# Row-contiguous order for the first two block rows: stream numbering, load order, scalar and tensor schedules, host packing

A Trainium2 kernel in raw Bass, reviewed for correctness before it was run.

## The reference

~~~python
import numpy as np
import jax
import jax.numpy as jnp
def _softmax(x, axis=-1):
    return jax.nn.softmax(x, axis=axis)
def _gelu(x):
    return jax.nn.gelu(x, approximate=True)
def _silu(x):
    return jax.nn.silu(x)
def _sigmoid(x):
    return jax.nn.sigmoid(x)
def _layernorm(x, axis=-1, eps=1e-05):
    m = jnp.mean(x, axis=axis, keepdims=True)
    v = jnp.var(x, axis=axis, keepdims=True)
    return (x - m) / jnp.sqrt(v + eps)
def _scatter_add(tgt, idx, src, axis=0):
    return tgt.at[idx].add(src)
def _segment_sum(src, seg, n):
    return jax.ops.segment_sum(src, seg, n)
kernel_name = 'mk_adj_resnorm_d1_adj_r2_6f2131'
def setup_inputs(seed: int=0):
    np.random.seed(seed)
    _w = jnp.asarray
    def _rec_inputs():
        import jax
        import jax.numpy as jnp
        _gk = jax.random.key(seed)
        x = 0.5 + 0.2887 * jax.random.normal(jax.random.fold_in(_gk, 1), (4096, 256), jnp.float32)
        _a = jax.random.bernoulli(jax.random.fold_in(_gk, 2), 0.00195312, (4096, 4096))
        _a = jnp.logical_or(_a, jnp.eye(4096, dtype=bool))
        _af = _a.astype(jnp.float32)
        _af = _af * jax.random.uniform(jax.random.fold_in(_gk, 3), (4096, 4096), jnp.float32, 0.05, 1)
        adj = _af
        return (x, adj)
    x, adj = _rec_inputs()
    def _L0_gnn_setup():
        import jax, jax.numpy as jnp
        import numpy as np
        N = 4096
        IN_C = 256
        OUT_C = 256
        key = jax.random.key(seed)
        k1, k2, k3 = jax.random.split(key, 3)
        adj_matrix = jax.random.uniform(k1, (N, N), dtype=jnp.float32)
        x = jax.random.uniform(k2, (N, IN_C), dtype=jnp.float32)
        weight = jax.random.uniform(k3, (IN_C, OUT_C), dtype=jnp.float32) / 4 - 0.125
        return {'x': x, 'adj_matrix': adj_matrix, 'weight': weight}
    _L0_gnn_all = _L0_gnn_setup()
    _L0_gnn_in = {k: v for k, v in _L0_gnn_all.items() if k in ('weight',)}
    del _L0_gnn_all
    return {'x': x, 'adj': adj, 'L0_gnn_weight': _L0_gnn_in['weight']}
def reference(x, adj, L0_gnn_weight):
    import jax
    import jax.numpy as jnp
    def _L0_gnn_ref(x, adj_matrix, weight):
        import jax, jax.numpy as jnp
        import numpy as np
        N = 4096
        IN_C = 256
        OUT_C = 256
        n = adj_matrix.shape[0]
        deg = jnp.sum(adj_matrix, axis=1)
        dinv = (deg + 1.0) ** (-0.5)
        aug = dinv[:, None] * (adj_matrix + jnp.eye(n, dtype=adj_matrix.dtype)) * dinv[None, :]
        return jax.nn.relu(aug @ x @ weight)
    x = _layernorm(x + _L0_gnn_ref(x, adj, L0_gnn_weight), axis=-1)
    return x
_drawn_inputs = setup_inputs
def setup_inputs(seed=0):
    import zlib
    import numpy as np
    out = dict(_drawn_inputs(seed))
    spreads = {}
    factors = {}
    for name, (base, spread) in spreads.items():
        noise = np.random.default_rng([zlib.crc32(name.encode()), seed]).standard_normal(out[name].shape)
        drawn = base * np.exp(spread * noise) if base else spread * noise
        out[name] = jnp.asarray(drawn.astype(out[name].dtype))
    for name, factor in factors.items():
        out[name] = (out[name] * factor).astype(out[name].dtype)
    return out
~~~

## The kernel before

This version passed the check below.

~~~python
import concourse.bass as bass
from concourse import mybir
from contextlib import ExitStack
P = 128
N = 4096
C = 256
CT = C // P
R = 512
T = R // P
B = N // R
BLK = T * R
HALF = BLK // 2
EPS = 1e-5
RAW_SLOTS = 4
SPLIT_SLOTS = 2
NAT_SLOTS = 3
XT_SLOTS = 2
X_SLOTS = 5
EARLY = 3
def low(k):
    return max(k + 1, 2)
def start(k):
    return sum(low(r) for r in range(k))
def upper(k):
    return sum(B - low(r) for r in range(k))
def place(k, j):
    return k + 2 * j if k < 2 else start(k) + j
BY_VECTOR = [upper(2) - 1, upper(3) + 1, upper(3) + 3]
PHASE1 = start(B)
TOTAL = B * B
ORDER = [3, 6, 2, 5, 1, 4, 0]
def schedule():
    rows = [(k, [(place(k, j), j) for j in range(low(k))]) for k in range(B)]
    n = PHASE1
    for k in ORDER:
        rows.append((k, [(n + i, low(k) + i) for i in range(B - low(k))]))
        n += B - low(k)
    return rows
def nat_turns(k):
    left, slots = B - 1 - k, k - 1 if k > EARLY else k + 1
    turns = [left // slots + (i < left % slots) for i in range(slots)]
    return turns + [0] * (k + 1 - slots)
def build(nc, at, nat, xt, w, x, out):
    f32 = mybir.dt.float32
    f32r = mybir.dt.float32r
    ALU = mybir.AluOpType
    ACT = mybir.ActivationFunctionType
    AX = mybir.AxisListType
    ctx = ExitStack()
    with ctx:
        def sb(name, shape, dt=f32):
            return ctx.enter_context(nc.sbuf_tensor(name, shape, dt))
        def bank(name):
            return ctx.enter_context(nc.psum_tensor(name, [P, 512], f32))
        def sem(name):
            return ctx.enter_context(nc.semaphore(name))
        raw = sb("raw", [P, RAW_SLOTS * BLK])
        hi = sb("hi", [P, SPLIT_SLOTS * BLK], f32r)
        lo = sb("lo", [P, SPLIT_SLOTS * BLK], f32r)
        hi_f = hi[:, :].bitcast(f32)
        natx = sb("natx", [P, NAT_SLOTS * BLK])
        y = sb("y", [P, N // P, 2, C], f32r)
        y_f = y[:, :, :, :].bitcast(f32)
        xw = sb("xw", [P, N // P, C])
        colsum = sb("colsum", [P, BLK])
        folded = sb("folded", [P, R])
        xts = sb("xts", [P, XT_SLOTS, CT, R])
        ws = sb("ws", [P, CT, C])
        ones = sb("ones", [P, 1])
        ident = sb("ident", [P, P])
        natsum = sb("natsum", [P, B, T, B])
        natdeg = sb("natdeg", [P, T])
        deg = sb("deg", [P, T])
        root = sb("root", [P, 2, T])
        inv = sb("inv", [P, T])
        tmp = sb("tmp", [P, T])
        dinv = sb("dinv", [P, N // P])
        stats = sb("stats", [P, 2, T, 6])
        moments = sb("moments", [P, 2, T, 2])
        var = sb("var", [P, 2, T])
        rstd = sb("rstd", [P, T])
        zbanks = [[bank(f"z{s}{c}") for c in range(CT)] for s in range(2)]
        side = [bank(f"side{h}") for h in range(2)]
        deg_bank = bank("degsum")
        w_loaded = sem("w_loaded")
        xt_loaded = [sem(f"xt_loaded{s}") for s in range(XT_SLOTS)]
        raw_loaded = [sem(f"raw_loaded{s}") for s in range(RAW_SLOTS)]
        nat_loaded = [sem(f"nat_loaded{s}") for s in range(NAT_SLOTS)]
        x_loaded = [sem(f"x_loaded{s}") for s in range(X_SLOTS)]
        stored = [sem(f"stored{s}") for s in range(X_SLOTS)]
        raw_ready = sem("raw_ready")
        ident_zero = sem("ident_zero")
        ident_ready = sem("ident_ready")
        consts = sem("consts")
        xw_done = sem("xw_done")
        xw_copied = sem("xw_copied")
        diag_ready = sem("diag_ready")
        hi_ready = sem("hi_ready")
        lo_ready = sem("lo_ready")
        halves_used = sem("halves_used")
        summed = sem("summed")
        fold_done = sem("fold_done")
        nat_summed = sem("nat_summed")
        nat_summed_v = sem("nat_summed_v")
        deg_summed = sem("deg_summed")
        var_ready = sem("var_ready")
        root_ready = sem("root_ready")
        dinv_ready = sem("dinv_ready")
        yhi_ready = sem("yhi_ready")
        y_ready = sem("y_ready")
        z_copied = sem("z_copied")
        z_added = sem("z_added")
        turned = sem("turned")
        relu_done = sem("relu_done")
        normed = sem("normed")
        step = sem("step")
        DIAG = [place(k, k) for k in range(B)]
        ROWS = schedule()
        FINISH = [B - 1] + ORDER
        LAST = [ROWS[B - 1 + e][1][-1][0] for e in range(B)]
        SUMMED = {place(k, j): start(k) - k + max(j, 1) for k in range(B) for j in range(low(k))}
        def raw_at(n, a=0, size=BLK):
            return raw[:, bass.ds((n % RAW_SLOTS) * BLK + a, size)]
        def split_at(tensor, n, a=0, size=BLK):
            return tensor[:, bass.ds((n % SPLIT_SLOTS) * BLK + a, size)]
        def zt(k):
            return xw[:, k * T:(k + 1) * T, :].rearrange("p t c -> p (t c)").rearrange(
                "p (c r) -> p c r", c=CT)
        def xslot(e):
            s = e % X_SLOTS
            return natx[:, s * T * C:(s + 1) * T * C].rearrange("p (t c) -> p t c", c=C)
        def relu_slot(e):
            return xts[:, e % XT_SLOTS, :, :].rearrange("p c r -> p (c r)").rearrange(
                "p (t c) -> p t c", c=C)
        def sweep(eng, start, stop, body):
            if stop - start >= 3:
                with eng.Fori(start, stop) as n:
                    body(n)
            else:
                for n in range(start, stop):
                    body(n)
        block = ctx.enter_context(nc.Block())
        @block.sync
        def _(sp):
            sp.dma_start(ws[:, :, :], w).then_inc(w_loaded, 16)
            def load_xt(b):
                if b >= XT_SLOTS:
                    sp.wait_ge(xw_done, 2 * (b - XT_SLOTS) + 2)
                sp.dma_start(xts[:, b % XT_SLOTS, :, :], xt[b]).then_inc(xt_loaded[b % XT_SLOTS], 16)
            def load_raw(n):
                if n >= RAW_SLOTS:
                    sp.wait_ge(lo_ready, 2 * (n - RAW_SLOTS) + 2)
                    if n - RAW_SLOTS < start(EARLY):
                        sp.wait_ge(summed, SUMMED[n - RAW_SLOTS])
                sp.dma_start(raw_at(n), at[n]).then_inc(raw_loaded[n % RAW_SLOTS], 16)
            def load_nat(m):
                if m >= NAT_SLOTS:
                    former = m - NAT_SLOTS
                    vector = sum(v <= former for v in BY_VECTOR)
                    if former in BY_VECTOR:
                        sp.wait_ge(nat_summed_v, vector)
                    else:
                        sp.wait_ge(nat_summed, former - vector + 1)
                s = m % NAT_SLOTS
                sp.dma_start(natx[:, s * BLK:(s + 1) * BLK], nat[m]).then_inc(nat_loaded[s], 16)
            load_xt(0)
            load_xt(1)
            for k in range(B):
                if k == 0:
                    for n in range(3):
                        load_raw(n)
                        load_xt(n + XT_SLOTS)
                    for i in range(B - low(0)):
                        load_nat(i)
                        if i + 3 + XT_SLOTS < B:
                            load_xt(i + 3 + XT_SLOTS)
                elif k < EARLY:
                    for n in range(start(k) + (k == 1), start(k + 1)):
                        load_raw(n)
                    for i in range(B - low(k)):
                        load_nat(upper(k) + i)
                else:
                    m = upper(k)
                    for j, turns in enumerate(nat_turns(k)):
                        load_raw(start(k) + j)
                        for _ in range(turns):
                            load_nat(m)
                            m += 1
            sp.wait_ge(nat_summed, upper(B) - len(BY_VECTOR))
            def load_x(e):
                if e >= X_SLOTS:
                    sp.wait_ge(stored[e % X_SLOTS], 16 * (e // X_SLOTS))
                sp.dma_start(xslot(e), x[FINISH[e]]).then_inc(x_loaded[e % X_SLOTS], 16)
            def store(e):
                sp.wait_ge(normed, T * (e + 1))
                sp.dma_start(out[FINISH[e]], xslot(e)).then_inc(stored[e % X_SLOTS], 16)
            for e in range(X_SLOTS):
                load_x(e)
            n = PHASE1
            for e in range(B):
                stop = min(TOTAL, LAST[e] + RAW_SLOTS + 5)
                for i in range(n, stop):
                    load_raw(i)
                n = max(n, stop)
                store(e)
                if e + X_SLOTS < B:
                    load_x(e + X_SLOTS)
            for s in range(X_SLOTS):
                sp.wait_ge(stored[s], 16 * len(range(s, B, X_SLOTS)))
        @block.gpsimd
        def _(pool):
            nc.gpsimd.memset(ident[:, :], 0.0).then_inc(ident_zero, 1)
            pool.wait_ge(ident_zero, 1)
            nc.gpsimd.affine_select(out=ident[:, :], in_=ident[:, :], compare_op=ALU.not_equal, fill=1.0,
                                    base=0, pattern=[[-1, P]], channel_multiplier=1).then_inc(ident_ready, 1)
            with pool.Fori(0, TOTAL // RAW_SLOTS) as i:
                for s in range(RAW_SLOTS):
                    pool.wait_ge(raw_loaded[s], 16 * (i + 1))
                    pool.sem_inc(raw_ready, 1)
        @block.scalar
        def _(act):
            def round_hi(n):
                act.wait_ge(raw_ready, n + 1)
                for h in range(2):
                    if not isinstance(n, int) or n >= SPLIT_SLOTS:
                        act.wait_ge(halves_used, 2 * (n - SPLIT_SLOTS) + h + 1)
                    nc.scalar.activation(split_at(hi, n, h * HALF, HALF), raw_at(n, h * HALF, HALF),
                                         ACT.Copy).then_inc(hi_ready, 1)
            def round_diag(k):
                act.wait_ge(diag_ready, k + 1)
                round_hi(DIAG[k])
            def sum_nat(k, i):
                m = upper(k) + i
                if m in BY_VECTOR:
                    return
                s = m % NAT_SLOTS
                act.wait_ge(nat_loaded[s], 16 * (m // NAT_SLOTS + 1))
                if m == 0:
                    act.wait_ge(consts, 1)
                for t in range(T):
                    a = natx[:, s * BLK + t * R:s * BLK + (t + 1) * R]
                    last = nc.scalar.activation(a, a, ACT.Copy, accum_out=natsum[:, k, t, i:i + 1])
                last.then_inc(nat_summed, 1)
            def copy_xw(b):
                for h in range(2):
                    act.wait_ge(xw_done, 2 * b + h + 1)
                    nc.scalar.activation(xw[:, b * T + 2 * h:b * T + 2 * h + 2, :], side[h][:, :],
                                         ACT.Copy).then_inc(xw_copied, 1)
            def take_root(i, src):
                act.wait_ge(var_ready, i + 1)
                nc.scalar.activation(root[:, i % 2, :], src, ACT.Sqrt).then_inc(root_ready, 1)
            def hi_of_y(k):
                act.wait_ge(dinv_ready, k + 1)
                for t in range(k * T, (k + 1) * T):
                    nc.scalar.activation(y[:, t, 0, :], xw[:, t, :], ACT.Copy,
                                         scale=dinv[:, t:t + 1]).then_inc(yhi_ready, 1)
            def copy_z(k):
                act.wait_ge(halves_used, 2 * place(k, low(k) - 1) + 2)
                act.wait_ge(y_ready, k + 1)
                for c in range(CT):
                    last = nc.scalar.activation(zt(k)[:, c, :], zbanks[k % 2][c][:, :], ACT.Copy)
                last.then_inc(z_copied, 1)
            def relu(e):
                k = FINISH[e]
                if e >= XT_SLOTS:
                    act.wait_ge(var_ready, B + e - XT_SLOTS + 1)
                for t in range(T):
                    act.wait_ge(turned, T * e + t // 2 * 2 + 2)
                    nc.scalar.activation(relu_slot(e)[:, t, :], side[t // 2][:, t % 2 * C:(t % 2 + 1) * C],
                                         ACT.Relu, scale=dinv[:, k * T + t:k * T + t + 1]).then_inc(relu_done, 1)
            for k in range(B):
                n0 = start(k)
                if k == 0:
                    for b in range(4):
                        copy_xw(b)
                    for i in range(B - low(0)):
                        sum_nat(0, i)
                        if i + 4 < B:
                            copy_xw(i + 4)
                elif k == 1:
                    for i in range(B - low(1)):
                        sum_nat(1, i)
                        if i == 3:
                            round_hi(2)
                elif k == 2:
                    round_hi(n0)
                    copy_z(0)
                    for i in range(2, B - low(2)):
                        sum_nat(2, i)
                    round_hi(n0 + 1)
                else:
                    i = 0
                    for j, turns in enumerate(nat_turns(k)[:k]):
                        if turns or j < 2:
                            round_hi(n0 + j)
                            first = j + 1
                        if k == EARLY and j == 0:
                            copy_z(1)
                        if j == 1:
                            copy_z(k - 1)
                        for _ in range(turns):
                            sum_nat(k, i)
                            i += 1
                    sweep(act, n0 + first, n0 + k, round_hi)
                take_root(k, deg[:, :])
                hi_of_y(k)
                if k == 1:
                    sum_nat(2, 0)
                    sum_nat(2, 1)
                round_diag(k)
                if k == 0:
                    round_hi(1)
            n = PHASE1
            for busy in sorted({PHASE1, *(n + 2 for n in LAST), *(n + 4 for n in LAST)}):
                sweep(act, n, min(busy + 1, TOTAL), round_hi)
                n = busy + 1
                if busy == PHASE1:
                    copy_z(B - 1)
                for e in range(B):
                    if busy == LAST[e] + 4:
                        take_root(B + e, var[:, e % 2, :])
                    if busy == LAST[e] + 2:
                        relu(e)
        @block.vector
        def _(dve):
            chain = [0]
            def link(instruction):
                chain[0] += 1
                instruction.then_inc(step, 1)
                dve.wait_ge(step, chain[0])
            nc.vector.memset(ones[:, :], 1.0)
            nc.vector.memset(natsum[:, :, :, :], 0.0).then_inc(consts, 1)
            def add_identity(k):
                n = DIAG[k]
                dve.wait_ge(raw_ready, n + 1)
                if k == 0:
                    dve.wait_ge(ident_ready, 1)
                s = n % RAW_SLOTS * BLK
                a = raw[:, s:s + (T - 1) * (R + P)].rearrange("p (u c) -> p u c", u=T - 1)[:, :, 0:P]
                b = raw[:, s + (T - 1) * (R + P):s + BLK]
                nc.vector.tensor_tensor(a, a, ident[:, :].unsqueeze(1).broadcast_to([P, T - 1, P]), ALU.add)
                nc.vector.tensor_tensor(b, b, ident[:, :], ALU.add).then_inc(diag_ready, 1)
                dve.wait_ge(diag_ready, k + 1)
            def sum_first(k):
                if k < 2:
                    add_identity(k)
                dve.wait_ge(raw_ready, place(k, 1) + 1)
                nc.vector.tensor_tensor(colsum[:, :], raw_at(place(k, 0)), raw_at(place(k, 1)),
                                        ALU.add).then_inc(summed, 1)
            def sum_next(k):
                def body(n):
                    dve.wait_ge(raw_ready, n + 1)
                    dve.wait_ge(summed, n - k - 1)
                    nc.vector.tensor_tensor(colsum[:, :], colsum[:, :], raw_at(n), ALU.add).then_inc(summed, 1)
                return body
            def sum_nat(k, i):
                m = upper(k) + i
                s = m % NAT_SLOTS
                dve.wait_ge(nat_loaded[s], 16 * (m // NAT_SLOTS + 1))
                nc.vector.tensor_reduce(natsum[:, k, :, i],
                                        natx[:, s * BLK:(s + 1) * BLK].rearrange("p (t r) -> p t r", t=T),
                                        AX.X, ALU.add).then_inc(nat_summed_v, 1)
            def fold(k):
                dve.wait_ge(summed, SUMMED[place(k, low(k) - 1)])
                link(nc.vector.tensor_tensor(colsum[:, 0:HALF], colsum[:, 0:HALF], colsum[:, HALF:BLK], ALU.add))
                if k:
                    dve.wait_ge(deg_summed, k)
                nc.vector.tensor_tensor(folded[:, :], colsum[:, 0:R], colsum[:, R:2 * R],
                                        ALU.add).then_inc(fold_done, 1)
            def take_half(n, h):
                dve.wait_ge(hi_ready, 2 * n + h + 1)
                nc.vector.tensor_tensor(split_at(lo, n, h * HALF, HALF), raw_at(n, h * HALF, HALF),
                                        split_at(hi_f, n, h * HALF, HALF), ALU.subtract).then_inc(lo_ready, 1)
            def take_lo(n):
                take_half(n, 0)
                take_half(n, 1)
            def refine(i, d, result):
                dve.wait_ge(root_ready, i + 1)
                dve.wait_ge(var_ready, i + 1)
                link(nc.vector.reciprocal(inv[:, :], root[:, i % 2, :]))
                link(nc.vector.scalar_tensor_tensor(out=tmp[:, :], in0=inv[:, :], scalar=-0.5, in1=inv[:, :],
                                                    op0=ALU.mult, op1=ALU.mult))
                link(nc.vector.tensor_tensor(tmp[:, :], tmp[:, :], d, ALU.mult))
                return nc.vector.scalar_tensor_tensor(out=result, in0=tmp[:, :], scalar=1.5, in1=inv[:, :],
                                                      op0=ALU.add, op1=ALU.mult)
            def scale_factors(k):
                dve.wait_ge(nat_summed, upper(k + 1) - sum(v < upper(k + 1) for v in BY_VECTOR))
                if k in (1, 3):
                    dve.wait_ge(nat_summed_v, sum(v < upper(k + 1) for v in BY_VECTOR))
                link(nc.vector.tensor_reduce(natdeg[:, :], natsum[:, k, :, :], AX.X, ALU.add))
                dve.wait_ge(deg_summed, k + 1)
                nc.vector.tensor_tensor(deg[:, :], deg_bank[:, 0:T], natdeg[:, :], ALU.add).then_inc(var_ready, 1)
                refine(k, deg[:, :], dinv[:, k * T:(k + 1) * T]).then_inc(dinv_ready, 1)
            def lo_of_y(k):
                dve.wait_ge(dinv_ready, k + 1)
                for t in range(k * T, (k + 1) * T):
                    dve.wait_ge(yhi_ready, t + 1)
                    last = nc.vector.scalar_tensor_tensor(out=y[:, t, 1, :], in0=xw[:, t, :],
                                                          scalar=dinv[:, t:t + 1], in1=y_f[:, t, 0, :],
                                                          op0=ALU.mult, op1=ALU.subtract)
                last.then_inc(y_ready, 1)
            def add_z(e):
                g = B - 1 + e
                a = zt(FINISH[e])
                dve.wait_ge(halves_used, 2 * LAST[e] + 2)
                dve.wait_ge(z_copied, FINISH[e] + 1)
                for c in range(CT):
                    last = nc.vector.tensor_tensor(a[:, c, :], a[:, c, :], zbanks[g % 2][c][:, :], ALU.add)
                last.then_inc(z_added, 1)
            def residual(e, tiles):
                xe = xslot(e)
                dve.wait_ge(x_loaded[e % X_SLOTS], 16 * (e // X_SLOTS + 1))
                for t in tiles:
                    dve.wait_ge(relu_done, T * e + t + 1)
                    last = nc.vector.tensor_tensor(xe[:, t, :], xe[:, t, :], relu_slot(e)[:, t, :], ALU.add)
                link(last)
                for t in tiles:
                    last = nc.vector.bn_stats(stats[:, e % 2, t, :], xe[:, t, :])
                link(last)
                for t in tiles:
                    last = nc.vector.bn_aggr(moments[:, e % 2, t, :], stats[:, e % 2, t, :])
                link(last)
                if T - 1 in tiles:
                    nc.vector.tensor_scalar(var[:, e % 2, :], moments[:, e % 2, :, 1], EPS, None, ALU.add).then_inc(var_ready, 1)
            def normalise(e):
                xe = xslot(e)
                link(refine(B + e, var[:, e % 2, :], rstd[:, :]))
                for t in range(T):
                    nc.vector.tensor_scalar(xe[:, t, :], xe[:, t, :], moments[:, e % 2, t, 0:1], rstd[:, t:t + 1],
                                            ALU.subtract, ALU.mult).then_inc(normed, 1)
            for k in range(B):
                n0 = start(k)
                if k < 2:
                    sum_first(k)
                    fold(k)
                    if k:
                        take_lo(2)
                        sum_nat(1, B - low(1) - 1)
                elif k == 2:
                    sum_first(2)
                    take_lo(n0)
                    add_identity(2)
                    sum_next(2)(n0 + 2)
                    fold(2)
                    take_lo(n0 + 1)
                else:
                    sum_first(k)
                    take_lo(n0)
                    if k == 3:
                        sum_nat(3, 1)
                    sum_next(k)(n0 + 2)
                    def middle(n, following=sum_next(k)):
                        take_lo(n)
                        following(n + 2)
                    sweep(dve, n0 + 1, n0 + k - 2, middle)
                    take_lo(n0 + k - 2)
                    add_identity(k)
                    sum_next(k)(n0 + k)
                    if k == 3:
                        sum_nat(3, 3)
                    fold(k)
                    take_lo(n0 + k - 1)
                scale_factors(k)
                lo_of_y(k)
                take_lo(DIAG[k])
                if k == 0:
                    take_lo(1)
            n = PHASE1
            for busy in sorted({n + after for n in LAST for after in (1, 2, 3, 4)}):
                sweep(dve, n, min(busy + 1, TOTAL), take_lo)
                n = busy + 1
                for e in range(1, B):
                    if busy == LAST[e] + 1:
                        add_z(e)
                for e in range(B):
                    if busy == LAST[e] + 2:
                        residual(e, (0, 1))
                    elif busy == LAST[e] + 3:
                        residual(e, (2, 3))
                    elif busy == LAST[e] + 4:
                        normalise(e)
        @block.tensor
        def _(pe):
            def multiply_x(b):
                s = b % XT_SLOTS
                if b == 0:
                    pe.wait_ge(w_loaded, 16)
                pe.wait_ge(xt_loaded[s], 16 * (b // XT_SLOTS + 1))
                for h in range(2):
                    if b:
                        pe.wait_ge(xw_copied, 2 * (b - 1) + h + 1)
                    for q in range(2):
                        t = 2 * h + q
                        for c in range(CT):
                            last = nc.tensor.matmul(side[h][:, q * C:(q + 1) * C],
                                                    xts[:, s, c, t * P:(t + 1) * P], ws[:, c, :],
                                                    start=(c == 0), stop=(c == CT - 1))
                    last.then_inc(xw_done, 1)
            def sum_degrees(k):
                pe.wait_ge(fold_done, k + 1)
                if k == 0:
                    pe.wait_ge(consts, 1)
                else:
                    pe.wait_ge(var_ready, k)
                for t in range(T):
                    last = nc.tensor.matmul(deg_bank[:, t:t + 1], folded[:, t * P:(t + 1) * P], ones[:, :],
                                            start=True, stop=True)
                last.then_inc(deg_summed, 1)
            def multiply(g, n, j, first, last):
                z = zbanks[g % 2]
                if first and 2 <= g < B + 2:
                    pe.wait_ge(z_copied, g - 1)
                elif first and g >= B + 2:
                    pe.wait_ge(z_added, g - B - 1)
                pe.wait_ge(y_ready, j + 1)
                for h in range(2):
                    pe.wait_ge(lo_ready, 2 * n + h + 1)
                    for u in range(h * T // 2, (h + 1) * T // 2):
                        a = n % SPLIT_SLOTS * BLK + u * R
                        opens, closes = first and u == 0, last and u == T - 1
                        for c in range(CT):
                            y_hi = y[:, j * T + u, 0, c * P:(c + 1) * P]
                            y_lo = y[:, j * T + u, 1, c * P:(c + 1) * P]
                            nc.tensor.matmul(z[c][:, :], y_hi, hi[:, a:a + R], start=opens, stop=False)
                            nc.tensor.matmul(z[c][:, :], y_hi, lo[:, a:a + R], start=False, stop=False)
                            done = nc.tensor.matmul(z[c][:, :], y_lo, hi[:, a:a + R], start=False, stop=closes)
                    done.then_inc(halves_used, 1)
            def turn_back(e):
                k = FINISH[e]
                if e:
                    pe.wait_ge(z_added, e)
                    pe.wait_ge(relu_done, T * e)
                else:
                    pe.wait_ge(z_copied, B)
                    pe.wait_ge(xw_copied, 2 * B)
                for t in range(T):
                    for c in range(CT):
                        a = t % 2 * C + c * P
                        last = nc.tensor.transpose(side[t // 2][:, a:a + P], zt(k)[:, c, t * P:(t + 1) * P],
                                                   ident[:, :])
                    last.then_inc(turned, 1)
            for b in range(B):
                multiply_x(b)
            sum_degrees(0)
            multiply(0, place(0, 0), 0, True, False)
            multiply(1, place(1, 0), 0, True, False)
            sum_degrees(1)
            multiply(0, place(0, 1), 1, False, True)
            multiply(1, place(1, 1), 1, False, True)
            for g in range(2, len(ROWS)):
                k, blocks = ROWS[g]
                for n, j in blocks:
                    if g < B and j == k - 1:
                        sum_degrees(k)
                    multiply(g, n, j, (n, j) == blocks[0], (n, j) == blocks[-1])
                    for e in range(B):
                        if n == LAST[e] + 1:
                            turn_back(e)
            turn_back(B - 1)
def kernel(x, adj, L0_gnn_weight):
    import numpy as np
    import concourse.bacc as bacc
    from concourse.bass_utils import run_bass_kernel_spmd
    x, adj, weight = (np.asarray(a) for a in (x, adj, L0_gnn_weight))
    tiles = adj.reshape(B, T, P, B, T, P)
    numbered = sorted((n, k, j) for k, blocks in schedule() for n, j in blocks)
    stream = [(k, j) for _, k, j in numbered]
    summed_only = [(k, j) for k in range(B) for j in range(low(k), B)]
    at = np.stack([tiles[k, :, :, j].transpose(3, 2, 0, 1).reshape(P, BLK) for k, j in stream])
    nat = np.stack([tiles[k, :, :, j].transpose(1, 0, 2, 3).reshape(P, BLK) for k, j in summed_only])
    xt = np.ascontiguousarray(x.reshape(B, R, 2, P).transpose(0, 3, 2, 1))
    xn = np.ascontiguousarray(x.reshape(B, T, P, C).transpose(0, 2, 1, 3))
    wn = np.ascontiguousarray(weight.reshape(2, P, C).transpose(1, 0, 2))
    nc = bacc.Bacc("TRN2", target_bir_lowering=False, num_devices=1)
    arrays = {"in_at": at, "in_nat": nat, "in_xt": xt, "in_w": wn, "in_x": xn}
    aps = [nc.dram_tensor(name, a.shape, mybir.dt.from_np(a.dtype), kind="ExternalInput").ap()
           for name, a in arrays.items()]
    aps.append(nc.dram_tensor("out", xn.shape, mybir.dt.float32, kind="ExternalOutput").ap())
    build(nc, *aps)
    r = run_bass_kernel_spmd(nc, [arrays], core_ids=[0])
    got = r.results[0]["out"]
    return np.ascontiguousarray(got.transpose(0, 2, 1, 3)).reshape(N, C)
~~~

## The change

The change drops the special interleaving of block rows 0 and 1, so every phase-1 row occupies consecutive stream positions given by `start(k) + j`. The schedule becomes a plain list of `(k, n0, j0, count)` rows, and the tensor engine walks it in one uniform loop. Row 0 issues the degree sums of rows 0 and 1 just before its two block multiplies. The sync queue loads only row 0's two raw blocks first and interleaves the remaining x tiles with the first natural-layout blocks, while the scalar engine alternates the matching copies and sums.

~~~diff
--- before.py
+++ after.py
@@ -22,19 +22,17 @@
 def start(k):
     return sum(low(r) for r in range(k))
 def upper(k):
     return sum(B - low(r) for r in range(k))
-def place(k, j):
-    return k + 2 * j if k < 2 else start(k) + j
 BY_VECTOR = [upper(2) - 1, upper(3) + 1, upper(3) + 3]
 PHASE1 = start(B)
 TOTAL = B * B
 ORDER = [3, 6, 2, 5, 1, 4, 0]
 def schedule():
-    rows = [(k, [(place(k, j), j) for j in range(low(k))]) for k in range(B)]
+    rows = [(k, start(k), 0, low(k)) for k in range(B)]
     n = PHASE1
     for k in ORDER:
-        rows.append((k, [(n + i, low(k) + i) for i in range(B - low(k))]))
+        rows.append((k, n, low(k), B - low(k)))
         n += B - low(k)
     return rows
 def nat_turns(k):
     left, slots = B - 1 - k, k - 1 if k > EARLY else k + 1
@@ -113,13 +111,13 @@
         turned = sem("turned")
         relu_done = sem("relu_done")
         normed = sem("normed")
         step = sem("step")
-        DIAG = [place(k, k) for k in range(B)]
+        DIAG = [start(k) + k for k in range(B)]
         ROWS = schedule()
         FINISH = [B - 1] + ORDER
-        LAST = [ROWS[B - 1 + e][1][-1][0] for e in range(B)]
-        SUMMED = {place(k, j): start(k) - k + max(j, 1) for k in range(B) for j in range(low(k))}
+        LAST = [ROWS[B - 1 + e][1] + ROWS[B - 1 + e][3] - 1 for e in range(B)]
+        SUMMED = [start(k) - k + max(j, 1) for k in range(B) for j in range(low(k))]
         def raw_at(n, a=0, size=BLK):
             return raw[:, bass.ds((n % RAW_SLOTS) * BLK + a, size)]
         def split_at(tensor, n, a=0, size=BLK):
             return tensor[:, bass.ds((n % SPLIT_SLOTS) * BLK + a, size)]
@@ -165,20 +163,14 @@
                 sp.dma_start(natx[:, s * BLK:(s + 1) * BLK], nat[m]).then_inc(nat_loaded[s], 16)
             load_xt(0)
             load_xt(1)
             for k in range(B):
-                if k == 0:
-                    for n in range(3):
-                        load_raw(n)
-                        load_xt(n + XT_SLOTS)
-                    for i in range(B - low(0)):
-                        load_nat(i)
-                        if i + 3 + XT_SLOTS < B:
-                            load_xt(i + 3 + XT_SLOTS)
-                elif k < EARLY:
-                    for n in range(start(k) + (k == 1), start(k + 1)):
-                        load_raw(n)
+                if k < EARLY:
+                    for j in range(low(k)):
+                        load_raw(start(k) + j)
                     for i in range(B - low(k)):
+                        if k == 0:
+                            load_xt(i + XT_SLOTS)
                         load_nat(upper(k) + i)
                 else:
                     m = upper(k)
                     for j, turns in enumerate(nat_turns(k)):
@@ -254,9 +246,9 @@
                 for t in range(k * T, (k + 1) * T):
                     nc.scalar.activation(y[:, t, 0, :], xw[:, t, :], ACT.Copy,
                                          scale=dinv[:, t:t + 1]).then_inc(yhi_ready, 1)
             def copy_z(k):
-                act.wait_ge(halves_used, 2 * place(k, low(k) - 1) + 2)
+                act.wait_ge(halves_used, 2 * DIAG[k] + 2)
                 act.wait_ge(y_ready, k + 1)
                 for c in range(CT):
                     last = nc.scalar.activation(zt(k)[:, c, :], zbanks[k % 2][c][:, :], ACT.Copy)
                 last.then_inc(z_copied, 1)
@@ -270,19 +262,18 @@
                                          ACT.Relu, scale=dinv[:, k * T + t:k * T + t + 1]).then_inc(relu_done, 1)
             for k in range(B):
                 n0 = start(k)
                 if k == 0:
-                    for b in range(4):
-                        copy_xw(b)
+                    copy_xw(0)
+                    copy_xw(1)
                     for i in range(B - low(0)):
                         sum_nat(0, i)
-                        if i + 4 < B:
-                            copy_xw(i + 4)
+                        copy_xw(i + 2)
                 elif k == 1:
                     for i in range(B - low(1)):
                         sum_nat(1, i)
                         if i == 3:
-                            round_hi(2)
+                            round_hi(n0)
                 elif k == 2:
                     round_hi(n0)
                     copy_z(0)
                     for i in range(2, B - low(2)):
@@ -341,13 +332,13 @@
                 nc.vector.tensor_tensor(a, a, ident[:, :].unsqueeze(1).broadcast_to([P, T - 1, P]), ALU.add)
                 nc.vector.tensor_tensor(b, b, ident[:, :], ALU.add).then_inc(diag_ready, 1)
                 dve.wait_ge(diag_ready, k + 1)
             def sum_first(k):
+                n0 = start(k)
                 if k < 2:
                     add_identity(k)
-                dve.wait_ge(raw_ready, place(k, 1) + 1)
-                nc.vector.tensor_tensor(colsum[:, :], raw_at(place(k, 0)), raw_at(place(k, 1)),
-                                        ALU.add).then_inc(summed, 1)
+                dve.wait_ge(raw_ready, n0 + 2)
+                nc.vector.tensor_tensor(colsum[:, :], raw_at(n0), raw_at(n0 + 1), ALU.add).then_inc(summed, 1)
             def sum_next(k):
                 def body(n):
                     dve.wait_ge(raw_ready, n + 1)
                     dve.wait_ge(summed, n - k - 1)
@@ -360,9 +351,9 @@
                 nc.vector.tensor_reduce(natsum[:, k, :, i],
                                         natx[:, s * BLK:(s + 1) * BLK].rearrange("p (t r) -> p t r", t=T),
                                         AX.X, ALU.add).then_inc(nat_summed_v, 1)
             def fold(k):
-                dve.wait_ge(summed, SUMMED[place(k, low(k) - 1)])
+                dve.wait_ge(summed, SUMMED[start(k + 1) - 1])
                 link(nc.vector.tensor_tensor(colsum[:, 0:HALF], colsum[:, 0:HALF], colsum[:, HALF:BLK], ALU.add))
                 if k:
                     dve.wait_ge(deg_summed, k)
                 nc.vector.tensor_tensor(folded[:, :], colsum[:, 0:R], colsum[:, R:2 * R],
@@ -433,9 +424,9 @@
                 if k < 2:
                     sum_first(k)
                     fold(k)
                     if k:
-                        take_lo(2)
+                        take_lo(n0)
                         sum_nat(1, B - low(1) - 1)
                 elif k == 2:
                     sum_first(2)
                     take_lo(n0)
@@ -461,9 +452,9 @@
                     fold(k)
                     take_lo(n0 + k - 1)
                 scale_factors(k)
                 lo_of_y(k)
-                take_lo(DIAG[k])
+                take_lo(n0 + k)
                 if k == 0:
                     take_lo(1)
             n = PHASE1
             for busy in sorted({n + after for n in LAST for after in (1, 2, 3, 4)}):
@@ -540,35 +531,29 @@
                                                    ident[:, :])
                     last.then_inc(turned, 1)
             for b in range(B):
                 multiply_x(b)
-            sum_degrees(0)
-            multiply(0, place(0, 0), 0, True, False)
-            multiply(1, place(1, 0), 0, True, False)
-            sum_degrees(1)
-            multiply(0, place(0, 1), 1, False, True)
-            multiply(1, place(1, 1), 1, False, True)
-            for g in range(2, len(ROWS)):
-                k, blocks = ROWS[g]
-                for n, j in blocks:
-                    if g < B and j == k - 1:
+            for g, (k, n0, j0, count) in enumerate(ROWS):
+                for i in range(count):
+                    if g == 0:
+                        sum_degrees(i)
+                    elif 2 <= g < B and i == k - 1:
                         sum_degrees(k)
-                    multiply(g, n, j, (n, j) == blocks[0], (n, j) == blocks[-1])
+                    multiply(g, n0 + i, j0 + i, i == 0, i == count - 1)
                     for e in range(B):
-                        if n == LAST[e] + 1:
+                        if n0 + i == LAST[e] + 1:
                             turn_back(e)
             turn_back(B - 1)
 def kernel(x, adj, L0_gnn_weight):
     import numpy as np
     import concourse.bacc as bacc
     from concourse.bass_utils import run_bass_kernel_spmd
     x, adj, weight = (np.asarray(a) for a in (x, adj, L0_gnn_weight))
-    tiles = adj.reshape(B, T, P, B, T, P)
-    numbered = sorted((n, k, j) for k, blocks in schedule() for n, j in blocks)
-    stream = [(k, j) for _, k, j in numbered]
+    blocks = adj.reshape(B, T, P, B, T, P)
+    stream = [(k, j0 + i) for k, _, j0, count in schedule() for i in range(count)]
     summed_only = [(k, j) for k in range(B) for j in range(low(k), B)]
-    at = np.stack([tiles[k, :, :, j].transpose(3, 2, 0, 1).reshape(P, BLK) for k, j in stream])
-    nat = np.stack([tiles[k, :, :, j].transpose(1, 0, 2, 3).reshape(P, BLK) for k, j in summed_only])
+    at = np.stack([blocks[k, :, :, j].transpose(3, 2, 0, 1).reshape(P, BLK) for k, j in stream])
+    nat = np.stack([blocks[k, :, :, j].transpose(1, 0, 2, 3).reshape(P, BLK) for k, j in summed_only])
     xt = np.ascontiguousarray(x.reshape(B, R, 2, P).transpose(0, 3, 2, 1))
     xn = np.ascontiguousarray(x.reshape(B, T, P, C).transpose(0, 2, 1, 3))
     wn = np.ascontiguousarray(weight.reshape(2, P, C).transpose(1, 0, 2))
     nc = bacc.Bacc("TRN2", target_bir_lowering=False, num_devices=1)
~~~

## The check

The check is the build for the chip, then a run in the instruction-level simulator with its race detector on. The run must end, and the outputs must be finite and agree with the reference within bounds. The ways it can end:

A. it passes
B. a data race: two accesses to the same memory (SBUF, PSUM or DRAM) that nothing orders, a PSUM bank conflict among them
C. a semaphore race: a wait that different increments can meet, or an increment or clear that is not ordered with a wait and can change what the wait sees
D. deadlock or hang: instructions wait on each other for ever, whether the build finds the cycle, the simulator stops, or the run times out
E. NaN or inf turns up in an output or on the way
F. wrong values: finite, but they differ from the reference by more than the check allows
G. a read of memory that was never written or still holds another tile's data, or an access out of bounds
H. the build refuses the kernel: no space, an operand or instruction that the hardware rules do not allow, or a check of the builder such as low-precision accumulation
I. the chip stops the program with an error

## The review, before the run

**Numbering.** `low` is 2,2,3,4,…,8, so `start` is 0,2,4,7,11,16,22,29,37. Stream slots 0,1 are row 0 and slots 2,3 are row 1. The host's `stream` walks the same `schedule()` in order, so index n matches. `DIAG` is 0,3,6,10,15,21,28,36. The new `LAST` still starts 36,40,41. No use of `place` remains.

**Least trusted place: `copy_z(0)`.** It now waits `halves_used >= 2 * DIAG[k] + 2`. For k=0 the diagonal is slot 0 but the row's last block is slot 1, so this wait is 2 where 4 is needed. Taken alone, it would let ScalarE read `zbanks[0]` while `multiply(0, 1, 1)` still writes it.

The only call sits directly after `round_hi(n0)` with n0=4 in the `k == 2` branch. That call waits `2 * (n - SPLIT_SLOTS) + h + 1`, which is 5 and then 6, on the same queue. TensorE alone increments `halves_used`, in slot order, so 6 means slots 0 to 2 are complete. The read is therefore ordered. Overwriting `xw` rows 0 to 3 is guarded by `y_ready >= 1`. For k≥1 the diagonal is the last block.

**z banks.** Row 0 now finishes in bank pair 0 before row 1 opens pair 1. g=2 waits `z_copied >= 1`, and g=3 waits 2. Each bank has one open accumulation group at a time.

**Split slots.** `hi_ready`, `lo_ready` and `halves_used` all advance in order 0,1,2,3.
- `round_hi(2)` needs `halves_used` 1 and 2. These come from `multiply(0,0,0)`, which precedes `sum_degrees(1)` on TensorE.
- `round_hi(3)` needs 3 and 4, so it needs `y_ready >= 2`. `hi_of_y(1)` precedes `round_diag(1)` on ScalarE, and VectorE runs `lo_of_y(1)` before `take_lo(3)`. There is no cycle.
- `lo` reuse is covered because `hi_ready` already implies the slot was consumed.

**Raw slots.** `SUMMED` begins 1,1,2,2,3,3,4.
- Raw 4 and 5 wait `summed >= 1` with `lo_ready` 2 and 4.
- Raw 6 and 7 wait `summed >= 2` with `lo_ready` 6 and 8.
- `take_lo(2)` runs before `sum_nat(1, 5)` on VectorE and depends on nothing from row 2, so `load_raw(6)` cannot block the later nat loads.
- `sum_first(1)` needs raw 2 and 3. These fill empty slots and are issued before row 1's nats.

**Opening loads.** `load_xt(i + XT_SLOTS)` covers blocks 2 to 7, and `copy_xw` covers 0, 1 and `i + 2`, up to 7.
- `load_xt(5)` needs `multiply_x(3)`, hence `copy_xw(2)`, hence nat 0, which is already issued.
- `load_xt(6)` needs nat 1, and `load_xt(7)` needs nat 2. Both are already issued.
- `load_nat(3..5)` wait `nat_summed` 1 to 3, which is consistent.
- DMA semaphores are reused only after their consumer has waited.

**Nat loads at the row boundary.** ScalarE wants nats 12 and 13 before `round_diag(1)`. SyncE reaches them after raw 4 to 6, which need only `lo_ready >= 6`. `load_nat(14)` waits `nat_summed_v >= 1`, supplied by `sum_nat(1, 5)`.

**Degrees.** `sum_degrees(1)` waits `fold_done >= 2` and `var_ready >= 1`. `fold(1)` waits `deg_summed >= 1` before rewriting `folded`. For g from 2 to 7, `i == k - 1` equals the old `j == k - 1`. `scale_factors(1)` needs 11 scalar sums and one vector sum, both reachable.

**Diagonals.** `add_identity` touches raw 0 and raw 3 before the column sum, ordered by `diag_ready`. `round_hi(1)` and `round_hi(2)` still read off-diagonal blocks.

**Unchanged.** Phase 2, PSUM widths, dtypes, refinement, normalisation and stores are untouched, and the per-row accumulation order is the same.

Chances: A 90%, B 4%, C 1%, D 3%, E 0.5%, F 1%, G 0.2%, H 0.2%, I 0.1%.

Forecast: A.

## The result

The version passed the check.

## Why

The run passed, so every wait was met and the race detector found nothing. What follows is read from the code. No version with a part left out was run.

**Row 0's copy out of PSUM.** `copy_z` now waits `act.wait_ge(halves_used, 2 * DIAG[k] + 2)`. Row 0 has two blocks, in slots 0 and 1, but `DIAG[0]` is 0, so the line waits for 2 where 4 is needed. From row 1 on, the diagonal is the row's last block and the line is exact.

Row 0 is saved by earlier waits on the same ScalarE queue. `round_hi` waits `2 * (n - SPLIT_SLOTS) + h + 1`. `round_diag(1)` rounds slot 3 and so waits for 3 and 4, which already covers slots 0 and 1. `round_hi(n0)` with n0 = 4 then waits for 5 and 6. Only TensorE increments `halves_used`, in slot order, so both banks of `zbanks[0]` are finished when `copy_z(0)` reads them.

Moving `copy_z(0)` ahead of `round_diag(1)` would break this. The highest value waited for there is 2, from slot 2, and TensorE could still be adding slot 1 into the bank being read (not run).

**A new dependency through slot 1.** Slot 1 used to hold row 1's block 0 and needed only `y_ready` 1. It now holds row 0's block 1, and `pe.wait_ge(y_ready, j + 1)` asks for 2. Rounding slot 3 needs slot 1 consumed, so it now needs row 1 of y.

Three orders keep this free of a cycle:
- On TensorE, `sum_degrees(i)` at `g == 0` puts `sum_degrees(1)` before `multiply(0, 1, 1)`.
- On ScalarE, `hi_of_y(k)` comes before `round_diag(k)`.
- On VectorE, `lo_of_y(k)` comes before `take_lo(n0 + k)`.

Had `sum_degrees(1)` followed that multiply, TensorE would wait for `y_ready` 2 while VectorE, in `scale_factors(1)`, waited for `deg_summed` 2 (not run).

**One degree sum per row.** The guard `2 <= g < B and i == k - 1` skips g = 1, where i = 0 would match k - 1. Without the lower bound, row 1 would be summed twice and every `deg_summed` wait for 3 or more would open one row early (not run).

**Opening loads.** ScalarE now runs `copy_xw(i + 2)` after `sum_nat(0, i)`. `load_xt(5)` waits for `multiply_x(3)`, which needs `copy_xw(2)`, which stands behind nat 0. SyncE issues nat 0 right after `load_xt(2)`. `load_xt(6)` and `load_xt(7)` stand behind nats 1 and 2, also issued already. Loading all x tiles before any nat would hang: SyncE at `load_xt(5)`, ScalarE waiting for nat 0 (not run).

**Raw slots.** `SUMMED` as a list begins 1, 1, 2, 2, 3, 3, 4. Raw 4 to 7 wait for `summed` 1, 1, 2, 2 and `lo_ready` 2, 4, 6, 8. A slot is therefore refilled only after its column sum and its split. `take_lo(2)` waits for `round_hi(2)`, which ScalarE issues before it asks for nats 12 and 13, so `load_raw(6)`, which stands ahead of those nats on SyncE, does not hang on them.

**Indices.** Host `stream` and device `ROWS` come from the same `schedule()`, and `DIAG` is 0, 3, 6, 10, 15, 21, 28, 36.

The result does not show whether the kernel became faster or slower, or how near any output came to its bound.

## On a chip

The Trainium skill, page "PSUM — Partial Sum Buffer", says the hardware neither arbitrates nor stalls when two engines meet in one bank and quadrant; a chip run would rest on the semaphore order argued above, and none is shown. The hi/lo split also depends on how the chip rounds into `f32r`, which nothing shown settles.

## The review in hindsight

The forecast was right. The deciding step was to take the suspicious line, find the number it ought to hold ("this wait is 2 where 4 is needed"), and then look along the same queue for an earlier wait that supplies it, instead of stopping at the short number.

The cover is wider than the review says. It credits `round_hi(n0)` with waits 5 and 6, but `round_diag(1)` earlier on ScalarE had already waited for 4, exactly what row 0 needs. By this reading, swapping `round_hi(n0)` and `copy_z(0)` would leave the read covered (not run), and the fragile point lies further back, before `round_diag(1)`.

The review also found the dependency that the renumbering created, `round_hi(3)` needing `y_ready >= 2`, and closed it with the program order on ScalarE and VectorE. The line that raw 4 to 6 "need only `lo_ready >= 6`" leaves out the `summed` waits, but its own paragraph on raw slots gives them.

## What to carry to other kernels

When a change renumbers a stream, recompute every wait derived from a slot number, above all where a general formula meets a short or irregular row. A wait that comes out too small needs cover from elsewhere, such as an earlier wait on the same queue, on the same in-order semaphore, that already reached the needed value; find that cover and note which moves would lose it. Then ask which slot now holds a block with later inputs, and trace whether the next user of its buffer stands ahead of the work that makes those inputs.
